# Double-buffering the x tiles: two SBUF buffers, earlier loads, and a re-ordered load, store and gather schedule around them

A Trainium2 kernel in raw Bass, reviewed for correctness before it was run.

## The reference

~~~python
import numpy as np
import jax
import jax.numpy as jnp
def _softmax(x, axis=-1):
    return jax.nn.softmax(x, axis=axis)
def _gelu(x):
    return jax.nn.gelu(x, approximate=True)
def _silu(x):
    return jax.nn.silu(x)
def _sigmoid(x):
    return jax.nn.sigmoid(x)
def _layernorm(x, axis=-1, eps=1e-05):
    m = jnp.mean(x, axis=axis, keepdims=True)
    v = jnp.var(x, axis=axis, keepdims=True)
    return (x - m) / jnp.sqrt(v + eps)
def _scatter_add(tgt, idx, src, axis=0):
    return tgt.at[idx].add(src)
def _segment_sum(src, seg, n):
    return jax.ops.segment_sum(src, seg, n)
kernel_name = 'mk_cond_resid_d4_seqx_r4_8ca259'
def setup_inputs(seed: int=0):
    np.random.seed(seed)
    _w = jnp.asarray
    def _rec_inputs():
        import jax
        import jax.numpy as jnp
        _rk = jax.random.key(seed)
        x = -0.000125 + 0.9999 * jax.random.normal(jax.random.fold_in(_rk, 1), (64, 64, 512), jnp.float32)
        _lenS = 64 - jax.random.randint(jax.random.fold_in(_rk, 7), (64,), 0, max(1, 64 // 4) + 1, jnp.int32)
        _lenS2 = 64 - jax.random.randint(jax.random.fold_in(_rk, 8), (64,), 0, max(1, 64 // 4) + 1, jnp.int32)
        itok_B_0_3 = jax.random.randint(jax.random.fold_in(_rk, 11), (64,), 0, 4, jnp.int32)
        itok_B_0_6 = jax.random.randint(jax.random.fold_in(_rk, 12), (64,), 0, 7, jnp.int32)
        itok_B_0_7 = jax.random.randint(jax.random.fold_in(_rk, 13), (64,), 0, 8, jnp.int32)
        itok_B_1_198 = jax.random.randint(jax.random.fold_in(_rk, 14), (64,), 1, 199, jnp.int32)
        return (x, itok_B_0_3, itok_B_0_6, itok_B_0_7, itok_B_1_198)
    x, itok_B_0_3, itok_B_0_6, itok_B_0_7, itok_B_1_198 = _rec_inputs()
    def _L0_cond_setup():
        import jax, jax.numpy as jnp
        import numpy as np
        B, S, D_IN, D_OUT, R, E = (8, 512, 512, 512, 16, 4)
        key = jax.random.key(seed)
        ks = jax.random.split(key, 7)
        x = jax.random.normal(ks[0], (B, S, D_IN), dtype=jnp.float32)
        W_base = jax.random.normal(ks[1], (D_OUT, D_IN), dtype=jnp.float32) * 0.02
        Wt = jax.random.normal(ks[2], (D_IN, D_IN), dtype=jnp.float32) * 0.02
        A = jax.random.normal(ks[3], (E, R, D_IN), dtype=jnp.float32) * 0.02
        B_w = jax.random.normal(ks[4], (E, D_OUT, R), dtype=jnp.float32) * 0.02
        Wp = jax.random.normal(ks[5], (D_OUT, D_OUT), dtype=jnp.float32) * 0.02
        scaling = jnp.ones((E,), dtype=jnp.float32)
        adapter_idx = jax.random.randint(ks[6], (B,), 0, E)
        return {'x': x, 'W_base': W_base, 'Wt': Wt, 'A': A, 'B_w': B_w, 'Wp': Wp, 'scaling': scaling, 'adapter_idx': adapter_idx}
    _L0_cond_all = _L0_cond_setup()
    _L0_cond_in = {k: v for k, v in _L0_cond_all.items() if k in ('W_base', 'Wt', 'A', 'B_w', 'Wp', 'scaling')}
    del _L0_cond_all
    def _L1_cond_setup():
        import jax, jax.numpy as jnp
        import numpy as np
        B, T, D_IN, D_OUT = (16, 512, 512, 512)
        N_ADAPTERS, RANK = (8, 16)
        key = jax.random.key(seed)
        k_x, k_w, k_a, k_b, k_s, k_idx = jax.random.split(key, 6)
        x = jax.random.normal(k_x, (B, T, D_IN), dtype=jnp.float32)
        W = jax.random.normal(k_w, (D_OUT, D_IN), dtype=jnp.float32) * (1.0 / np.sqrt(D_IN))
        A = jax.random.normal(k_a, (N_ADAPTERS, RANK, D_IN), dtype=jnp.float32) * 0.02
        Bm = jax.random.normal(k_b, (N_ADAPTERS, D_OUT, RANK), dtype=jnp.float32) * 0.02
        scalings = jnp.ones((N_ADAPTERS,), dtype=jnp.float32)
        adapter_idx = jax.random.randint(k_idx, (B,), 0, N_ADAPTERS, dtype=jnp.int32)
        return {'x': x, 'W': W, 'A': A, 'Bm': Bm, 'scalings': scalings, 'adapter_idx': adapter_idx}
    _L1_cond_all = _L1_cond_setup()
    _L1_cond_in = {k: v for k, v in _L1_cond_all.items() if k in ('W', 'A', 'Bm', 'scalings')}
    del _L1_cond_all
    def _L2_cond_setup():
        import jax, jax.numpy as jnp
        import numpy as np
        B, C, D, T, N_SUBJECTS = (128, 64, 64, 512, 8)
        key = jax.random.key(seed)
        kx, ks, kw = jax.random.split(key, 3)
        x = jax.random.normal(kx, (B, C, T), dtype=jnp.float32)
        subjects = jax.random.randint(ks, (B,), 0, N_SUBJECTS, dtype=jnp.int64)
        weights = jax.random.normal(kw, (N_SUBJECTS, C, D), dtype=jnp.float32) * (1.0 / C ** 0.5)
        return {'x': x, 'subjects': subjects, 'weights': weights}
    _L2_cond_all = _L2_cond_setup()
    _L2_cond_in = {k: v for k, v in _L2_cond_all.items() if k in ('weights',)}
    del _L2_cond_all
    def _L3_cond_setup():
        import jax, jax.numpy as jnp
        import numpy as np
        B, C, T = (128, 64, 512)
        S, D = (200, 64)
        key = jax.random.key(seed)
        k1, k2, k3 = jax.random.split(key, 3)
        x = jax.random.normal(k1, (B, C, T), dtype=jnp.float32)
        conditions = jax.random.randint(k2, (B,), 0, S, dtype=jnp.int64)
        weights = jax.random.normal(k3, (S, C, D), dtype=jnp.float32) / jnp.sqrt(jnp.float32(C))
        return {'x': x, 'conditions': conditions, 'weights': weights}
    _L3_cond_all = _L3_cond_setup()
    _L3_cond_in = {k: v for k, v in _L3_cond_all.items() if k in ('weights',)}
    del _L3_cond_all
    return {'x': x, 'itok_B_0_3': itok_B_0_3, 'itok_B_0_6': itok_B_0_6, 'itok_B_0_7': itok_B_0_7, 'itok_B_1_198': itok_B_1_198, 'L0_cond_W_base': _L0_cond_in['W_base'], 'L0_cond_Wt': _L0_cond_in['Wt'], 'L0_cond_A': _L0_cond_in['A'], 'L0_cond_B_w': _L0_cond_in['B_w'], 'L0_cond_Wp': _L0_cond_in['Wp'], 'L0_cond_scaling': _L0_cond_in['scaling'], 'L1_cond_W': _L1_cond_in['W'], 'L1_cond_A': _L1_cond_in['A'], 'L1_cond_Bm': _L1_cond_in['Bm'], 'L1_cond_scalings': _L1_cond_in['scalings'], 'L2_cond_weights': _L2_cond_in['weights'], 'L3_cond_weights': _L3_cond_in['weights']}
def reference(x, itok_B_0_3, itok_B_0_6, itok_B_0_7, itok_B_1_198, L0_cond_W_base, L0_cond_Wt, L0_cond_A, L0_cond_B_w, L0_cond_Wp, L0_cond_scaling, L1_cond_W, L1_cond_A, L1_cond_Bm, L1_cond_scalings, L2_cond_weights, L3_cond_weights):
    import jax
    import jax.numpy as jnp
    def _L0_cond_ref(x, W_base, Wt, A, B_w, Wp, scaling, adapter_idx):
        import jax, jax.numpy as jnp
        import numpy as np
        B, S, D_IN, D_OUT, R, E = (8, 512, 512, 512, 16, 4)
        base = jnp.einsum('bsi,oi->bso', x, W_base)
        h = jnp.einsum('bsi,ji->bsj', x, Wt)
        Ab = A[adapter_idx]
        Bb = B_w[adapter_idx]
        sc = scaling[adapter_idx]
        z = jnp.einsum('bsj,brj->bsr', h, Ab)
        l = jnp.einsum('bsr,bor->bso', z, Bb)
        lora_out = jnp.einsum('bso,po->bsp', l, Wp) * sc[:, None, None]
        return base + lora_out
    def _L1_cond_ref(x, W, A, Bm, scalings, adapter_idx):
        import jax, jax.numpy as jnp
        import numpy as np
        B, T, D_IN, D_OUT = (16, 512, 512, 512)
        N_ADAPTERS, RANK = (8, 16)
        H = jnp.einsum('btd,od->bto', x, W)
        A_b = A[adapter_idx]
        B_b = Bm[adapter_idx]
        s_b = scalings[adapter_idx]
        xa = jnp.einsum('btd,brd->btr', x, A_b)
        delta = jnp.einsum('btr,bor->bto', xa, B_b)
        delta = jax.lax.stop_gradient(delta * s_b[:, None, None])
        return H + delta
    def _L2_cond_ref(x, subjects, weights):
        import jax, jax.numpy as jnp
        import numpy as np
        B, C, D, T, N_SUBJECTS = (128, 64, 64, 512, 8)
        w = weights[subjects]
        out = jnp.einsum('bct,bcd->bdt', x, w)
        return out
    def _L3_cond_ref(x, conditions, weights):
        import jax, jax.numpy as jnp
        import numpy as np
        B, C, T = (128, 64, 512)
        S, D = (200, 64)
        w = weights[conditions]
        return jnp.einsum('bct,bcd->bdt', x, w)
    x = x + _L0_cond_ref(x, L0_cond_W_base, L0_cond_Wt, L0_cond_A, L0_cond_B_w, L0_cond_Wp, L0_cond_scaling, itok_B_0_3)
    x = x + _L1_cond_ref(x, L1_cond_W, L1_cond_A, L1_cond_Bm, L1_cond_scalings, itok_B_0_6)
    x = x + _L2_cond_ref(x, itok_B_0_7, L2_cond_weights)
    x = x + _L3_cond_ref(x, itok_B_1_198, L3_cond_weights)
    return x
_drawn_inputs = setup_inputs
def setup_inputs(seed=0):
    import zlib
    import numpy as np
    out = dict(_drawn_inputs(seed))
    spreads = {'L0_cond_scaling': (1.0, 0.6), 'L1_cond_scalings': (1.0, 0.6)}
    factors = {'L0_cond_Wt': 8.0,
     'L0_cond_A': 8.0,
     'L0_cond_B_w': 8.0,
     'L0_cond_Wp': 8.0,
     'L0_cond_W_base': 5.857}
    for name, (base, spread) in spreads.items():
        noise = np.random.default_rng([zlib.crc32(name.encode()), seed]).standard_normal(out[name].shape)
        drawn = base * np.exp(spread * noise) if base else spread * noise
        out[name] = jnp.asarray(drawn.astype(out[name].dtype))
    for name, factor in factors.items():
        out[name] = (out[name] * factor).astype(out[name].dtype)
    return out
~~~

## The kernel before

This version passed the check below.

Parts that the change does not touch are left out, as marked.

~~~python
from contextlib import ExitStack
import concourse.bass as bass
from concourse import mybir
ALU = mybir.AluOpType
ACT = mybir.ActivationFunctionType
F32 = mybir.dt.float32
F32R = mybir.dt.float32r
I32 = mybir.dt.int32
PART = 128
BATCH = 64
SEQ = 64
D = 512
RANK = 16
E0 = 4
E1 = 8
E2 = 8
E3 = 200
KC = D // PART
PAIRS = BATCH * SEQ // PART
QUAD = 4
QUADS = PAIRS // QUAD
W3_FIRST = 12
W3_TURN = 4
R0 = E0 * RANK
R1 = E1 * RANK
EF = E0 * E1
ZR = 4 * RANK
W2J = E2 * SEQ // PART
def wait(eng, sem, value):
    if not isinstance(value, int) or value > 0:
        eng.wait_ge(sem, value)
def build(nc, x, e0_ids, e1_ids, e2_ids, e3_ids, w_base, w_t, a0, b0, w_p, s0, w1, a1, b1, s1, w2, w3, out):
    ctx = ExitStack()
    with ctx:
        def sb(name, shape, dt=F32, of=ctx):
            return of.enter_context(nc.sbuf_tensor(name, shape, dt))
        def sem(name):
            return ctx.enter_context(nc.semaphore(name))
        v_table = nc.dram_tensor("v_table", [EF * RANK + R1, D], F32, kind="Internal").ap()
# ... lines 40 to 58 left out
        v_rows = sb("v_rows", [PART, 2, QUADS], I32)
        first = ExitStack()
        w1_sb = sb("w1_sb", [PART, KC, KC, PART], of=first)
        wp_sb = sb("wp_sb", [PART, KC, D], of=first)
        first.close()
        g01 = sb("g01", [PART, 2, KC, D], F32R)
        second = ExitStack()
# ... lines 66 to 91 left out
        gu1T = sb("gu1T", [PART, D])
        v1 = sb("v1", [PART, D])
        cross_sum = sb("cross_sum", [PART, R0])
        cross = sb("cross", [PART, 2, R0])
        v0g1_low = sb("v0g1_low", [R0, D])
        v0g1 = sb("v0g1", [PART, D])
        v_tab = sb("v_tab", [PART, E1 // 2, D])
        u_tab = sb("u_tab", [PART, KC, E0 + E1, RANK])
        w2T = sb("w2T", [PART, E2, SEQ])
        w3_all = sb("w3_all", [PART, PAIRS, SEQ])
        p_now = sb("p_now", [PART, QUAD, SEQ])
        w2_sel = sb("w2_sel", [PART, QUAD, SEQ])
        w3_now = sb("w3_now", [PART, QUAD, SEQ])
        w2_next = sb("w2_next", [PART, QUAD, SEQ])
        w3_next = sb("w3_next", [PART, QUAD, SEQ])
        x_raw = sb("x_raw", [PART, QUAD, D])
        z = sb("z", [PART, 2, SEQ])
        y_ps = ctx.enter_context(nc.psum_tensor("y_ps", [PART, QUAD, D], F32))
        o_ps = [ctx.enter_context(nc.psum_tensor(f"o_ps{n}", [PART, D], F32)) for n in range(QUAD)]
        bank = [y_ps[:, 0, :], y_ps[:, 1, :], y_ps[:, 2, :], o_ps[2][:, :],
                o_ps[0][:, :], o_ps[1][:, :], y_ps[:, 3, :], o_ps[3][:, :]]
        ones_set = sem("ones_set")
        ident_set = sem("ident_set")
        ident2_set = sem("ident2_set")
        ids_in, ids_f_set = sem("ids_in"), sem("ids_f_set")
        ids_spread, ids_set = sem("ids_spread"), sem("ids_set")
        a1_in = sem("a1_in")
        w1_in = [sem(f"w1_in{k}") for k in range(KC)]
        wb_in = [sem(f"wb_in{k}") for k in range(KC)]
        a0_in, wt_in = sem("a0_in"), sem("wt_in")
        wp_in = [sem(f"wp_in{h}") for h in range(2)]
# ... lines 123 to 134 left out
        w2_placed = sem("w2_placed")
        p_done, p_set = sem("p_done"), sem("p_set")
        x_in = [sem(f"x_in{h}") for h in range(2)]
        y_done, yh_set, yl_set = sem("y_done"), sem("yh_set"), sem("yl_set")
        yf_set = sem("yf_set")
        u_placed = sem("u_placed")
        z_done, z_set = sem("z_done"), sem("z_set")
        v_in = sem("v_in")
        v_done = sem("v_done")
        o_done, o_set, o_set_dve = sem("o_done"), sem("o_set"), sem("o_set_dve")
# ... lines 145 to 148 left out
        ORDER = {"g1_0": 0, "g1_0d": 2, "g1_1": 1, "g1_2": 2, "g1_3": 6, "wpT_0": 0, "wpT_1": 1, "wpT_2": 2, "wpT_3": 6,
                 "a1T": 0, "a0T": 2, "w2T": 1, "vu": 6, "vuT": 0, "gu1T": 2, "v1": 1, "cross": 6,
                 "gu1": 2, "v0g1": 6,
                 "g01_0": 4, "g01_1": 5, "v_0": 1, "v_1": 2, "v_2": 0, "v_3": 6, "g01_2": 3, "g01_3": 7}
        ACT_STEPS = ["g1_0", "g1_0d", "g1_1", "wb_high_1", "g1_2", "g1_3", "wpT_0", "wb_high_2", "wpT_2", "a1T", "wb_high_3",
                     "vu", "v0T", "gu1T", "v1", "vuT", "gu1", "v0g1", "v0g1_both",
                     "g01_0", "g01_1", "g01_2", "g01_3"]
        DVE_STEPS = ["wb_high_0", "wb_high_0d", "wb_low_0", "g1_0", "g1_0d", "g1_1", "wb_low_1", "g1_2", "g1_3",
                     "wpT_1", "wb_low_2", "wpT_3", "a0T", "a1T", "w2T_0", "w2T", "wb_low_3",
                     "vuT", "cross_lows", "cross", "cross_even", "cross_odd", "v0g1",
                     "v_2", "v_1", "v_3", "v_0",
                     "g01_0", "g01_1", "g01_2", "g01_3"]
        ACT_DONE = {name: n + 1 for n, name in enumerate(ACT_STEPS)}
        DVE_DONE = {name: n + 1 for n, name in enumerate(DVE_STEPS)}
        place = {name: n for n, name in enumerate(ORDER)}
        def y_of(u):
            at = D // 2 * (u % 2)
            return y_ps[:, u // 2 * 2:u // 2 * 2 + 2, at:at + D // 2].rearrange("p b (k t) -> p b k t", k=KC)
        p_bank = y_ps[:, 1, 0:QUAD * SEQ]
        last_halves = (o_ps[QUAD - 1][:, 0:D // 2], y_ps[:, 2, 0:D // 2])
        def y_count(i, u):
            return u + 1 if isinstance(i, int) and i == 0 else QUAD * i + (u + 2) % QUAD + 1
        def z_rows(u, b):
            at = SEQ // 2 * (2 * (u % 2) + (b + u // 2) % 2)
            return slice(at, at + SEQ // 2)
        def bank_of(name):
            return bank[ORDER[name]]
        block = ctx.enter_context(nc.Block())
        @block.sync
        def _(sp):
            w1_rows = w1.rearrange("(c p) (k d) -> p k c d", p=PART, d=PART)
            wb_rows = w_base.rearrange("(c p) d -> p c d", p=PART)
            wp_rows = w_p.rearrange("(c p) d -> p c d", p=PART)
            def load_wb(k):
# ... lines 183 to 185 left out
                if k < 2:
                    load_wb(k)
            for h in range(2):
                sp.dma_start(wp_sb[:, 2 * h:2 * h + 2, :], wp_rows[:, 2 * h:2 * h + 2, :]).then_inc(wp_in[h], 16)
            load_wb(2)
            sp.dma_start(a1_sb[:, :], a1.rearrange("f r d -> (f r) d")).then_inc(a1_in, 16)
            sp.dma_start(a0_sb[:, :], a0.rearrange("e r d -> (e r) d")).then_inc(a0_in, 16)
            sp.dma_start(w2_sb[:, :, :], w2.rearrange("e (a j) d -> (e a) j d", j=W2J)).then_inc(w2_in, 16)
            sp.dma_start(s0_sb[:, :], s0.partition_broadcast(PART)).then_inc(b0_in, 16)
            sp.dma_start(b0_sb[:, :, :, :], b0.rearrange("e (p s) r -> p e s r", s=KC)).then_inc(b0_in, 16)
            sp.dma_start(wt_sb[:, :, :], w_t.rearrange("(c p) d -> p c d", p=PART)).then_inc(wt_in, 16)
            load_wb(3)
            sp.dma_start(s1_sb[:, :], s1.partition_broadcast(PART)).then_inc(b1_in, 16)
            sp.dma_start(b1_sb[:, :, :, :], b1.rearrange("e (p s) r -> p e s r", s=KC)).then_inc(b1_in, 16)
            def load(i, h):
                if isinstance(i, int) and i < 2:
                    wait(sp, y_done, 2 * i * (h + 1))
                else:
                    wait(sp, y_done, QUAD * (i - 1) + QUAD - 2 * h)
                sp.dma_start(x_raw[:, 2 * h:2 * h + 2, :],
                             x_rows[:, bass.ds(QUAD * i + 2 * h, 2), :]).then_inc(x_in[h], 16)
            def store_last(u):
                if u % 2 == 1 and u < QUAD - 1:
                    sp.wait_ge(o_set_dve, 2 * (QUADS - 1) + 1)
                else:
                    sp.wait_ge(o_set, 2 * (QUADS - 1) + (u + 1) // 2 + 1)
                sp.dma_start(out_rows[:, PAIRS - QUAD + u, :], o_sb[:, u, :]).then_inc(o_out[u // 2], 16)
            def store(i, h):
                sp.wait_ge(o_set, 2 * i + h + 1)
                sp.wait_ge(o_set_dve, 2 * i + h + 1)
                sp.dma_start(out_rows[:, bass.ds(QUAD * i + 2 * h, 2), :],
                             o_sb[:, 2 * h:2 * h + 2, :]).then_inc(o_out[h], 16)
            for h in range(2):
                load(0, h)
            sp.wait_ge(setup_act, ACT_DONE["v1"])
            sp.dma_start(v_table[EF * RANK:, :], v1[:, :]).then_inc(table_out, 16)
            load(1, 0)
            for g in (2, 1, 3, 0):
                sp.wait_ge(setup_dve, DVE_DONE[f"v_{g}"])
                sp.dma_start(v_table[PART * g:PART * g + PART, :], v_tab[:, g, :]).then_inc(table_out, 16)
            load(1, 1)
            sp.wait_ge(v_in, 32)
            for h in (1, 0):
                load(2, h)
            store(0, 0)
            def turn(i, more=True):
                store(i - 1, 1)
                if more:
                    for h in (1, 0):
                        load(i + 2, h)
                store(i, 0)
            with sp.Fori(1, QUADS - 2) as i:
                turn(i)
            turn(QUADS - 2, more=False)
            store(QUADS - 2, 1)
            for u in range(QUAD - 1):
                store_last(u)
            for half in range(2):
                if half == 0:
                    sp.wait_ge(o_set_dve, 2 * QUADS)
                else:
                    sp.wait_ge(o_set, 2 * QUADS + 1)
                to = slice(D // 2 * half, D // 2 * half + D // 2)
                sp.dma_start(out_rows[:, PAIRS - 1, to], o_sb[:, QUAD - 1, to]).then_inc(o_out[1], 16)
            for h in range(2):
                sp.wait_ge(o_out[h], 16 * (QUADS - 1) + 32 + 16 * h)
        @block.gpsimd
        def _(pool):
            nc.gpsimd.memset(ident[:, :], 0.0).then_inc(ones_set, 1)
            nc.gpsimd.iota(lane[:, :], pattern=[[0, PAIRS]], base=0, channel_multiplier=1).then_inc(iota_set, 1)
# ... lines 256 to 262 left out
            nc.gpsimd.affine_select(out=owner[:, :], in_=owner[:, :], compare_op=ALU.is_ge, fill=0.0,
                                    base=RANK - 1, pattern=[[RANK, E1]], channel_multiplier=-1).then_inc(ident_set, 1)
            def gather_w3(pairs):
                for j in pairs:
                    pool.indirect_dma_start(
                        out=w3_all[:, j, :], out_offset=None, in_=w3_flat,
                        in_offset=bass.IndirectOffsetOnAxis(ap=w3_rows[:, j:j + 1], axis=0)
                    ).then_inc(w3_in[min(j // QUAD, 2)] if j < W3_FIRST else w3_more, 16)
            def fetch_v(i):
                wait(pool, v_done, 2 * QUAD * i)
                for h in range(2):
                    pool.indirect_dma_start(
                        out=v_sel[:, h, :], out_offset=None, in_=v_table,
                        in_offset=bass.IndirectOffsetOnAxis(ap=v_rows[:, h, i:i + 1], axis=0)
                    ).then_inc(v_in, 16)
            def place_u(i, h):
                code = pool.value_load(ef_code2[0:1, bass.ds(QUAD // 2 * i + h, 1)], min_val=0, max_val=(E0 * E1) ** 4 - 1)
                for u in range(2):
                    for b in range(2):
                        at = 5 * (2 * u + b)
                        for part, e in ((0, (code >> at) & (E0 - 1)), (1, ((code >> (at + 2)) & (E1 - 1)) + E0)):
                            nc.gpsimd.tensor_copy(
                                u_sel[2 * h + u][:, :, b, RANK * part:RANK * part + RANK],
                                u_tab[:, :, bass.ds(e, 1), :].rearrange("p k a r -> p k (a r)")
                            ).then_inc(u_placed, 1)
# ... lines 288 to 293 left out
                blk = w1_sb[:, k, k, :]
                nc.gpsimd.tensor_tensor(blk, blk, ident[:, :], ALU.add).then_inc(w1_plus, 1)
                if k < 2:
                    plus_wb(k)
            pool.wait_ge(rows_set, 1)
            gather_w3(range(0, 1))
            plus_wb(2)
            gather_w3(range(1, 5))
            plus_wb(3)
            gather_w3(range(5, W3_FIRST - 1))
            pool.wait_ge(code_set, 1)
            pool.wait_ge(setup_act, ACT_DONE["gu1"])
            for h in range(2):
                place_u(0, h)
            gather_w3(range(W3_FIRST - 1, W3_FIRST))
            def gather_turn(i):
                first = W3_FIRST + W3_TURN * i
                if first < PAIRS:
                    wait(pool, w3_more, 16 * W3_TURN * i)
                    gather_w3(range(first, first + W3_TURN))
            pool.wait_ge(z_done, 1)
            place_u(1, 0)
            pool.wait_ge(y_done, QUAD)
            pool.wait_ge(table_out, 16 * (1 + E1 // 2))
            pool.wait_ge(v_rows_set, 4)
            fetch_v(0)
            pool.wait_ge(z_done, 2)
            place_u(1, 1)
            pool.wait_ge(y_done, 2 * QUAD)
            gather_turn(0)
            fetch_v(1)
            for i in range(1, QUADS - 1):
                pool.wait_ge(z_done, i + 2)
                place_u(i + 1, 0)
                fetch_v(i + 1)
                gather_turn(i)
                place_u(i + 1, 1)
        @block.scalar
        def _(act):
            for n, t in enumerate((e0_ids, e1_ids, e2_ids, e3_ids)):
                act.dma_start(ids_row[:, n, :], t.partition_broadcast(1)).then_inc(ids_in, 16)
            def read(name, dst, src):
                act.wait_ge(setup_ps, place[name] + 1)
                nc.scalar.activation(dst, src, ACT.Copy).then_inc(setup_act, 1)
            def high(dst, src):
                nc.scalar.activation(dst, src, ACT.Copy).then_inc(setup_act, 1)
            def high_wb(k):
# ... lines 341 to 365 left out
            def high_y(i, u):
                act.wait_ge(yf_set, y_count(i, u))
                wait(act, o_done, QUAD * (i - 1) + u + 1)
                nc.scalar.activation(yy[u][:, :, 0, :], y_all[u][:, :, :], ACT.Copy).then_inc(yh_set, 1)
            def copy_p(i):
                act.wait_ge(p_done, 2 * QUAD * (i + 1))
                wait(act, y_done, QUAD * i)
                nc.scalar.activation(p_now[:, :, :], p_bank.rearrange("p (n d) -> p n d", d=SEQ),
                                     ACT.Copy).then_inc(p_set, 1)
            def copy_half_z(h):
                act.wait_ge(z_done, h + 1)
                nc.scalar.activation(z[:, h, :], y_ps[:, 0, SEQ * h:SEQ * h + SEQ], ACT.Copy).then_inc(z_set, 1)
            def copy_z(i, bank):
                act.wait_ge(z_done, i + 2)
                act.wait_ge(v_done, 2 * QUAD * i)
                nc.scalar.activation(z[:, :, :], bank[:, 0:2 * SEQ].rearrange("p (h t) -> p h t", h=2),
                                     ACT.Copy).then_inc(z_set, 1)
            def copy_out(i, u, by=None):
                if by is None:
                    act.wait_ge(o_done, QUAD * i + u + 1)
                else:
                    act.wait_ge(v_done, by)
                wait(act, o_out[u // 2], 16 * i)
                nc.scalar.activation(o_sb[:, u, :], o_ps[u][:, :], ACT.Copy).then_inc(o_set, 1)
            def turn(i, more=True):
                if more:
                    copy_p(i + 1)
                high_y(i, 3)
                copy_z(i, o_ps[0] if more else y_ps[:, 0, :])
                if more:
                    high_y(i + 1, 0)
                    copy_out(i, 0)
# ... lines 398 to 419 left out
            for u in (0, 2):
                copy_out(0, u, by=2 * QUAD)
            turn(1)
            with act.Fori(2, QUADS - 1) as i:
                turn(i)
            turn(QUADS - 1, more=False)
            copy_out(QUADS - 1, 0, by=2 * QUAD * QUADS)
            copy_out(QUADS - 1, 2)
# ... lines 428 to 431 left out
        def _(dve):
# ... lines 433 to 448 left out
            def find_row_shift():
# ... lines 450 to 453 left out
                for g in range(4):
                    rows = slice(2 * RANK * g, 2 * RANK * g + 2 * RANK)
                    link(nc.vector.scalar_tensor_tensor(
                        out=row_shift[rows, :], in0=is_e[rows, :], scalar=float(RANK - EF * RANK), in1=lane[rows, 0:1],
                        op0=ALU.mult, op1=ALU.add))
                    link(nc.vector.tensor_scalar(row_shift[rows, :], row_shift[rows, :],
                                                 float(EF * RANK - RANK - 2 * RANK * g), None, ALU.add))
            def find_v_rows():
# ... lines 462 to 467 left out
                for g in range(4):
                    rows = slice(2 * RANK * g, 2 * RANK * g + 2 * RANK)
                    step = 5 - 2 * (g % 2)
                    pick = ef_ids[rows, 2, :].rearrange("p (i c) -> p c i", i=QUADS)[:, g:g + step + 1:step]
                    nc.vector.scalar_tensor_tensor(
                        out=v_rows[rows, :, :], in0=pick, scalar=float(RANK),
                        in1=row_shift[rows, :].unsqueeze(2).to_broadcast([2 * RANK, 2, QUADS]),
                        op0=ALU.mult, op1=ALU.add).then_inc(v_rows_set, 1)
            def scale(n, b_in, b_sb, b_by, s_sb):
# ... lines 477 to 489 left out
            def low_wb(k):
                if k == 0:
                    dve.wait_ge(setup_dve, DVE_DONE["wb_high_0d"])
                    nc.vector.tensor_tensor(wb[:, 1, 0, :], wb_sb[:, 0, :], wb[:, 0, 0, :].bitcast(F32),
                                            ALU.subtract).then_inc(setup_dve, 1)
                else:
                    low(wb[:, 1, k, :], wb_sb[:, k, :], wb[:, 0, k, :], f"wb_high_{k}")
            def low_g1(k):
# ... lines 498 to 516 left out
            dve.wait_ge(ids_spread, 1)
            nc.vector.tensor_copy(ids[:, :, :].rearrange("p n b -> p (n b)"), y_ps[:, 3, 0:4 * BATCH]).then_inc(ids_set, 1)
            dve.wait_ge(ids_set, 1)
            find_w3_rows()
# ... lines 521 to 554 left out
            def copy_y(i, u):
                dve.wait_ge(y_done, QUAD * i + (QUAD if (u >= 2) == (isinstance(i, int) and i == 0) else 2))
                wait(dve, z_done, u // 2 + 1 if isinstance(i, int) and i == 1 else i + 1 if not isinstance(i, int) or i > 1 else 0)
                wait(dve, yl_set, QUAD * (i - 1) + u + 1)
                nc.vector.tensor_copy(y_all[u][:, :, :].rearrange("p k (b t) -> p b k t", b=2),
                                      y_of(u)).then_inc(yf_set, 1)
            def low_y(i, u):
                dve.wait_ge(yh_set, QUAD * i + u + 1)
                wait(dve, o_done, QUAD * (i - 1) + u + 1)
                nc.vector.tensor_tensor(yy[u][:, :, 1, :], y_all[u][:, :, :],
                                        yy[u][:, :, 0, :].bitcast(F32), ALU.subtract).then_inc(yl_set, 1)
            def add_w3(i, to=w3_now):
                if isinstance(i, int) and i < 3:
                    dve.wait_ge(w3_in[i], 16 * QUAD if i < 2 else 16 * (W3_FIRST - 2 * QUAD))
                else:
                    dve.wait_ge(w3_more, 16 * W3_TURN * (i - 2))
                if to is w3_now:
                    wait(dve, p_done, 2 * QUAD * i)
                nc.vector.tensor_tensor(to[:, :, :], w3_all[:, bass.ds(QUAD * i, QUAD), :], ident2[:, :].unsqueeze(1).to_broadcast([PART, QUAD, SEQ]),
                                        ALU.add).then_inc(w3_plus, 1)
            def load_g(i):
                return dve.value_load(g_code[0:1, bass.ds(i, 1)], min_val=0, max_val=E2 ** (2 * QUAD) - 1)
            def place_w2(i, to=w2_sel, code=None, pairs=range(QUAD)):
                if to is w2_sel:
                    wait(dve, p_done, 2 * QUAD * i)
                if code is None:
                    code = load_g(i)
# ... lines 582 to 588 left out
            def copy_out(i, u, by=None):
                if by is None:
                    dve.wait_ge(o_done, QUAD * i + u + 1)
                else:
                    dve.wait_ge(v_done, by)
                wait(dve, o_out[u // 2], 16 * i)
                nc.vector.tensor_copy(o_sb[:, u, :], o_ps[u][:, :]).then_inc(o_set_dve, 1)
            def turn(i, ahead=True, more=True):
                copy_out(i - 1, 3)
                low_y(i, 3)
# ... lines 599 to 655 left out
            copy_out(0, 1, by=2 * QUAD)
            turn(1)
            with dve.Fori(2, QUADS - 2) as i:
                turn(i)
            turn(QUADS - 2, ahead=False)
            turn(QUADS - 1, ahead=False, more=False)
            copy_out(QUADS - 1, 1)
            dve.wait_ge(o_done, PAIRS)
# ... lines 664 to 666 left out
        def _(pe):
            def free_bank(name):
# ... lines 669 to 674 left out
                if last in DVE_DONE:
                    pe.wait_ge(setup_dve, DVE_DONE[last])
            def mm(dst, lhsT, rhs, start, stop):
                return nc.tensor.matmul(dst, lhsT, rhs, start=start, stop=stop)
            def gu1T_part(chunks):
                for k in chunks:
                    for a, b in ((0, 0), (0, 1), (1, 0)):
                        last = mm(bank_of("gu1T"), a1T[:, a, k, :], wb[:, b, k, :],
                                  k == 0 and a == b == 0, k == KC - 1 and a == 1)
                return last
            def flip(name, src, chunks, rows=PART):
                for k in range(chunks):
                    last = nc.tensor.transpose(bank_of(name)[:, rows * k:rows * k + rows],
                                               src[:, PART * k:PART * k + PART], ident[0:rows, 0:rows])
                last.then_inc(setup_ps, 1)
            def g01_part(k, t, parts):
                for a, b in parts:
                    last = mm(bank_of(f"g01_{t}"), wb[:, a, k, PART * t:PART * t + PART], g1[:, b, k, :],
                              k == 0 and a == b == 0, k == KC - 1 and a == 1)
                return last
            def g01_high():
                pe.wait_ge(setup_act, ACT_DONE["g1_0d"])
# ... lines 697 to 701 left out
            def g01_step(k, blocks=range(KC)):
                pe.wait_ge(setup_dve, max(DVE_DONE["g1_0d" if k == 0 else f"g1_{k}"], DVE_DONE[f"wb_low_{k}"]))
                for t in blocks:
                    last = g01_part(k, t, ((0, 1), (1, 0)) if k == 0 else ((0, 0), (0, 1), (1, 0)))
                    if k == KC - 1:
                        last.then_inc(setup_ps, 1)
            def keep_warm(count):
                for _ in range(count):
                    nc.tensor.transpose(o_ps[3][:, 0:PART], ident[:, :], ident[:, :])
            pe.wait_ge(ident_set, 1)
            keep_warm(9)
# ... lines 713 to 728 left out
            pe.wait_ge(ids_f_set, 2)
            mm(y_ps[:, 3, 0:4 * BATCH], ones_row[:, :], ids_f[:, :, :].rearrange("p n b -> p (n b)"),
               True, True).then_inc(ids_spread, 1)
            flip_w1(2)
# ... lines 733 to 761 left out
            for s in range(KC):
                mm(bank_of("vu")[0:R0, :], b0_now[:, s, :, :].rearrange("p e r -> p (e r)"), wpT[:, s, :],
                   s == 0, s == KC - 1)
                last = mm(bank_of("vu")[R0:, :], a0T[:, s, :], wt_sb[:, s, :], s == 0, s == KC - 1)
            last.then_inc(setup_ps, 1)
            free_bank("gu1T")
# ... lines 768 to 782 left out
            for k in range(KC):
                both = (0, v0T[:, k, :, :].rearrange("p h r -> p (h r)"), 2 * R0)
                high = (1, v0T[:, k, 0, :], R0)
                for a, rhs, n in ((high, both) if k == KC - 1 else (both, high)):
                    last = mm(bank_of("cross")[:, 0:n], a1T[:, a, k, :], rhs, k == 0 and a == 0, k == KC - 1 and a == 0)
            last.then_inc(setup_ps, 1)
            free_bank("gu1")
            pe.wait_ge(setup_act, ACT_DONE["gu1T"])
            flip("gu1", gu1T, KC)
            def token_ready(i):
                pe.wait_ge(w2_placed, 2 * QUAD * (i + 1))
                pe.wait_ge(w3_plus, i + 1)
            def token_mix(i):
                w2_of, w3_of = (w2_next, w3_next) if isinstance(i, int) and i == 1 else (w2_sel, w3_now)
                for u in range(QUAD):
                    for b in range(2):
                        rows = slice(SEQ * b, SEQ * b + SEQ)
                        mm(p_bank[rows, SEQ * u:SEQ * u + SEQ], w2_of[rows, u, :], w3_of[rows, u, :],
                           True, True).then_inc(p_done, 1)
            def mix_ready(i, h):
                pe.wait_ge(x_in[h], 16 * (i + 1))
                pe.wait_ge(p_set, i + 1)
            def mix(h):
                for u in range(2 * h, 2 * h + 2):
                    for k in range(KC):
                        for half in range(2):
                            to = slice(SEQ * half, SEQ * half + SEQ)
                            col = D // 2 * (u % 2) + SEQ * k
                            d = PART * k + SEQ * half
                            for b in range(2):
                                rows = slice(SEQ * b, SEQ * b + SEQ)
                                last = mm(y_ps[to, 2 * h + b, col:col + SEQ], x_raw[rows, u, d:d + SEQ], p_now[rows, u, :],
                                          True, True)
                    last.then_inc(y_done, 1)
            def apply(i, u, first=False, behind_v=False, ready=None):
                pe.wait_ge(yl_set, QUAD * i + u + 1)
                for k in range(KC):
                    if first:
                        pe.wait_ge(setup_dve, DVE_DONE[f"g01_{k}"])
                    mm(o_ps[u][:, :], yy[u][:, k, 0, :], g01[:, 0, k, :], k == 0 and not behind_v, False)
                    mm(o_ps[u][:, :], yy[u][:, k, 0, :], g01[:, 1, k, :], False, False)
                    if k == KC - 1 and ready is not None:
                        ready()
                    last = mm(o_ps[u][:, :], yy[u][:, k, 1, :], g01[:, 0, k, :], False, behind_v and k == KC - 1)
                last.then_inc(o_done, 1)
            def v_ready(i):
                pe.wait_ge(z_set, i + 2)
                pe.wait_ge(v_in, 16 * 2 * (i + 1))
                wait(pe, o_set, 2 * i)
                wait(pe, o_set_dve, 2 * i)
            def add_v(opened, whole=QUAD):
                for u in range(QUAD):
                    for b in range(2):
                        rows, to = z_rows(u, b), slice(SEQ * b, SEQ * b + SEQ)
                        if u >= whole:
                            mm(last_halves[0][to, :], z[rows, u // 2, :], v_sel[rows, u // 2, 0:D // 2], True, False)
                            mm(last_halves[1][to, :], z[rows, u // 2, :], v_sel[rows, u // 2, D // 2:], True, False).then_inc(v_done, 1)
                            continue
                        mm(o_ps[u][to, :], z[rows, u // 2, :], v_sel[rows, u // 2, :],
                           u >= opened, u < opened).then_inc(v_done, 1)
            def place_ready(i):
                pe.wait_ge(u_placed, 4 * QUAD * (i + 1))
            def next_ready(i):
                pe.wait_ge(yf_set, QUAD * i + QUAD)
                token_ready(i + 1)
            def reduce(bank, h, ready=None):
                for k in range(KC):
                    if k == KC - 1 and ready is not None:
                        ready()
                    for u in range(2 * h, 2 * h + 2):
                        for b in range(2):
                            done = mm(bank[z_rows(u, b), SEQ * h:SEQ * h + SEQ], u_sel[u][:, k, b, :],
                                      y_all[u][:, k, SEQ * b:SEQ * b + SEQ], k == 0, k == KC - 1)
                return done
            def burst(i):
                token_mix(i + 1)
                place_ready(i)
                for h in range(2):
                    pe.wait_ge(x_in[h], 16 * (i + 2))
                pe.wait_ge(o_set, 2 * i - 1)
                reduce(o_ps[0], 0)
                reduce(o_ps[0], 1, lambda: pe.wait_ge(p_set, i + 2)).then_inc(z_done, 1)
                mix(1)
                mix(0)
                v_ready(i)
                add_v(0)
            def outputs(i, ready=None):
                for u in range(QUAD):
                    apply(i, u, behind_v=True, ready=ready if u == QUAD - 1 else None)
            pe.wait_ge(setup_act, ACT_DONE["v1"])
            token_ready(0)
            token_mix(0)
            free_bank("v0g1")
            pe.wait_ge(setup_dve, DVE_DONE["g1_3"])
            for k in range(KC):
                both = (0, v0T[:, k, :, :].rearrange("p h r -> p (h r)"), PART)
                high = (1, v0T[:, k, 0, :], R0)
                for b, lhsT, n in ((high, both) if k == KC - 1 else (both, high)):
                    last = mm(bank_of("v0g1")[0:n, :], lhsT, g1[:, b, k, :], k == 0 and b == 0, k == KC - 1 and b == 0)
            last.then_inc(setup_ps, 1)
            pe.wait_ge(setup_act, ACT_DONE["gu1"])
            mix_ready(0, 0)
            mix(0)
            g01_step(3, range(0, 2))
            pe.wait_ge(yf_set, 2)
            pe.wait_ge(setup_dve, DVE_DONE["cross_odd"])
            for g in range(E1 // 2):
                free_bank(f"v_{g}")
            for g in range(E1 // 2):
                rows = slice(2 * RANK * g, 2 * RANK * g + 2 * RANK)
                mm(bank_of(f"v_{g}"), cross[rows, :, :].rearrange("p f r -> p (f r)"), v1[rows, :],
                   True, True).then_inc(setup_ps, 1)
            g01_step(3, range(2, KC))
            pe.wait_ge(u_placed, 4 * 2)
            pe.wait_ge(setup_dve, DVE_DONE["v_2"])
            reduce(y_ps[:, 0, :], 0).then_inc(z_done, 1)
            mix_ready(0, 1)
            pe.wait_ge(setup_dve, DVE_DONE["v_3"])
            mix(1)
            token_ready(1)
            pe.wait_ge(setup_dve, DVE_DONE["v_0"])
            token_mix(1)
            for u in range(2):
                apply(0, u, first=True)
            pe.wait_ge(yf_set, QUAD)
            place_ready(0)
            pe.wait_ge(z_set, 1)
            reduce(y_ps[:, 0, :], 1).then_inc(z_done, 1)
            mix_ready(1, 1)
            mix(1)
            mix_ready(1, 0)
            pe.wait_ge(z_set, 2)
            mix(0)
            apply(0, 2, first=True)
            v_ready(0)
            add_v(3)
            apply(0, 3, behind_v=True, ready=lambda: next_ready(1))
            burst(1)
            with pe.Fori(1, QUADS - 2) as i:
                outputs(i, lambda: next_ready(i + 1))
                burst(i + 1)
            outputs(QUADS - 2)
            pe.wait_ge(yf_set, QUAD * QUADS)
            place_ready(QUADS - 1)
            reduce(y_ps[:, 0, :], 0)
            reduce(y_ps[:, 0, :], 1).then_inc(z_done, 1)
            pe.wait_ge(o_set, 2 * (QUADS - 1))
            apply(QUADS - 1, 0)
# ... lines 931 to 935 left out
            for half in range(2):
                to = slice(D // 2 * half, D // 2 * half + D // 2)
                for k in range(KC):
                    for a, g in ((0, 0), (0, 1), (1, 0)):
                        last = mm(last_halves[half], yy[QUAD - 1][:, k, a, :], g01[:, g, k, to],
                                  False, k == KC - 1 and a == 1)
                last.then_inc(o_done, 1)
_INS = ['x', 'itok_B_0_3', 'itok_B_0_6', 'itok_B_0_7', 'itok_B_1_198',
        'L0_cond_W_base', 'L0_cond_Wt', 'L0_cond_A', 'L0_cond_B_w', 'L0_cond_Wp', 'L0_cond_scaling',
        'L1_cond_W', 'L1_cond_A', 'L1_cond_Bm', 'L1_cond_scalings', 'L2_cond_weights', 'L3_cond_weights']
def kernel(**inputs):
    import numpy as _np
    import concourse.bacc as _bacc
    from concourse import mybir as _mybir
    from concourse.bass_utils import run_bass_kernel_spmd as _run
    nc = _bacc.Bacc("TRN2", target_bir_lowering=False, num_devices=1)
    arrays, args = {}, []
    for name in _INS:
        a = _np.ascontiguousarray(inputs[name])
        arrays[f"in_{name}_dram"] = a
        args.append(nc.dram_tensor(f"in_{name}_dram", a.shape, _mybir.dt.from_np(a.dtype), kind="ExternalInput").ap())
    args.append(nc.dram_tensor("out_dram", (BATCH, SEQ, D), F32, kind="ExternalOutput").ap())
    build(nc, *args)
    r = _run(nc, [arrays], core_ids=[0])
    return r.results[0]["out_dram"]
~~~

## The change

The single `x_raw` staging tile becomes `x_even` and `x_odd`, so the x loads of the first four turns no longer wait for the preceding turn's token mixing to release the buffer. Loads 0 and 1 are issued back to back at start-up, and loads 2 and 3 follow as soon as their buffer is free. The steady loop keeps using one buffer. Stores move to the end of each sync turn, the PE waits for x later inside `burst`, and one group of w3 gathers is split around `fetch_v(1)` so the V rows arrive sooner.

~~~diff
--- before.py
+++ after.py
@@ -103,9 +103,10 @@
         w2_sel = sb("w2_sel", [PART, QUAD, SEQ])
         w3_now = sb("w3_now", [PART, QUAD, SEQ])
         w2_next = sb("w2_next", [PART, QUAD, SEQ])
         w3_next = sb("w3_next", [PART, QUAD, SEQ])
-        x_raw = sb("x_raw", [PART, QUAD, D])
+        x_even = sb("x_even", [PART, QUAD, D])
+        x_odd = sb("x_odd", [PART, QUAD, D])
         z = sb("z", [PART, 2, SEQ])
         y_ps = ctx.enter_context(nc.psum_tensor("y_ps", [PART, QUAD, D], F32))
         o_ps = [ctx.enter_context(nc.psum_tensor(f"o_ps{n}", [PART, D], F32)) for n in range(QUAD)]
         bank = [y_ps[:, 0, :], y_ps[:, 1, :], y_ps[:, 2, :], o_ps[2][:, :],
@@ -163,8 +164,10 @@
         place = {name: n for n, name in enumerate(ORDER)}
         def y_of(u):
             at = D // 2 * (u % 2)
             return y_ps[:, u // 2 * 2:u // 2 * 2 + 2, at:at + D // 2].rearrange("p b (k t) -> p b k t", k=KC)
+        def x_of(i):
+            return x_even if isinstance(i, int) and i in (0, 2) else x_odd
         p_bank = y_ps[:, 1, 0:QUAD * SEQ]
         last_halves = (o_ps[QUAD - 1][:, 0:D // 2], y_ps[:, 2, 0:D // 2])
         def y_count(i, u):
             return u + 1 if isinstance(i, int) and i == 0 else QUAD * i + (u + 2) % QUAD + 1
@@ -197,13 +200,14 @@
             load_wb(3)
             sp.dma_start(s1_sb[:, :], s1.partition_broadcast(PART)).then_inc(b1_in, 16)
             sp.dma_start(b1_sb[:, :, :, :], b1.rearrange("e (p s) r -> p e s r", s=KC)).then_inc(b1_in, 16)
             def load(i, h):
-                if isinstance(i, int) and i < 2:
-                    wait(sp, y_done, 2 * i * (h + 1))
+                if isinstance(i, int) and i < 4:
+                    if i >= 2:
+                        sp.wait_ge(y_done, 2 * h + 2 if i == 2 else 2 * QUAD - 2 * h)
                 else:
-                    wait(sp, y_done, QUAD * (i - 1) + QUAD - 2 * h)
-                sp.dma_start(x_raw[:, 2 * h:2 * h + 2, :],
+                    sp.wait_ge(y_done, QUAD * (i - 1) + QUAD - 2 * h)
+                sp.dma_start(x_of(i)[:, 2 * h:2 * h + 2, :],
                              x_rows[:, bass.ds(QUAD * i + 2 * h, 2), :]).then_inc(x_in[h], 16)
             def store_last(u):
                 if u % 2 == 1 and u < QUAD - 1:
                     sp.wait_ge(o_set_dve, 2 * (QUADS - 1) + 1)
@@ -214,31 +218,32 @@
                 sp.wait_ge(o_set, 2 * i + h + 1)
                 sp.wait_ge(o_set_dve, 2 * i + h + 1)
                 sp.dma_start(out_rows[:, bass.ds(QUAD * i + 2 * h, 2), :],
                              o_sb[:, 2 * h:2 * h + 2, :]).then_inc(o_out[h], 16)
-            for h in range(2):
-                load(0, h)
+            for i in range(2):
+                for h in range(2):
+                    load(i, h)
             sp.wait_ge(setup_act, ACT_DONE["v1"])
             sp.dma_start(v_table[EF * RANK:, :], v1[:, :]).then_inc(table_out, 16)
-            load(1, 0)
             for g in (2, 1, 3, 0):
                 sp.wait_ge(setup_dve, DVE_DONE[f"v_{g}"])
                 sp.dma_start(v_table[PART * g:PART * g + PART, :], v_tab[:, g, :]).then_inc(table_out, 16)
-            load(1, 1)
-            sp.wait_ge(v_in, 32)
+            for h in range(2):
+                load(2, h)
             for h in (1, 0):
-                load(2, h)
+                load(3, h)
             store(0, 0)
+            store(0, 1)
             def turn(i, more=True):
-                store(i - 1, 1)
                 if more:
                     for h in (1, 0):
                         load(i + 2, h)
                 store(i, 0)
-            with sp.Fori(1, QUADS - 2) as i:
+                store(i, 1)
+            turn(1, more=False)
+            with sp.Fori(2, QUADS - 2) as i:
                 turn(i)
             turn(QUADS - 2, more=False)
-            store(QUADS - 2, 1)
             for u in range(QUAD - 1):
                 store_last(u)
             for half in range(2):
                 if half == 0:
@@ -305,13 +310,13 @@
             pool.wait_ge(setup_act, ACT_DONE["gu1"])
             for h in range(2):
                 place_u(0, h)
             gather_w3(range(W3_FIRST - 1, W3_FIRST))
-            def gather_turn(i):
+            def gather_turn(i, part=range(W3_TURN)):
                 first = W3_FIRST + W3_TURN * i
                 if first < PAIRS:
                     wait(pool, w3_more, 16 * W3_TURN * i)
-                    gather_w3(range(first, first + W3_TURN))
+                    gather_w3(first + n for n in part)
             pool.wait_ge(z_done, 1)
             place_u(1, 0)
             pool.wait_ge(y_done, QUAD)
             pool.wait_ge(table_out, 16 * (1 + E1 // 2))
@@ -319,10 +324,11 @@
             fetch_v(0)
             pool.wait_ge(z_done, 2)
             place_u(1, 1)
             pool.wait_ge(y_done, 2 * QUAD)
-            gather_turn(0)
+            gather_turn(0, range(0, 2))
             fetch_v(1)
+            gather_turn(0, range(2, W3_TURN))
             for i in range(1, QUADS - 1):
                 pool.wait_ge(z_done, i + 2)
                 place_u(i + 1, 0)
                 fetch_v(i + 1)
@@ -801,18 +807,18 @@
                            True, True).then_inc(p_done, 1)
             def mix_ready(i, h):
                 pe.wait_ge(x_in[h], 16 * (i + 1))
                 pe.wait_ge(p_set, i + 1)
-            def mix(h):
+            def mix(i, h):
                 for u in range(2 * h, 2 * h + 2):
                     for k in range(KC):
                         for half in range(2):
                             to = slice(SEQ * half, SEQ * half + SEQ)
                             col = D // 2 * (u % 2) + SEQ * k
                             d = PART * k + SEQ * half
                             for b in range(2):
                                 rows = slice(SEQ * b, SEQ * b + SEQ)
-                                last = mm(y_ps[to, 2 * h + b, col:col + SEQ], x_raw[rows, u, d:d + SEQ], p_now[rows, u, :],
+                                last = mm(y_ps[to, 2 * h + b, col:col + SEQ], x_of(i)[rows, u, d:d + SEQ], p_now[rows, u, :],
                                           True, True)
                     last.then_inc(y_done, 1)
             def apply(i, u, first=False, behind_v=False, ready=None):
                 pe.wait_ge(yl_set, QUAD * i + u + 1)
@@ -856,15 +862,17 @@
                 return done
             def burst(i):
                 token_mix(i + 1)
                 place_ready(i)
-                for h in range(2):
-                    pe.wait_ge(x_in[h], 16 * (i + 2))
                 pe.wait_ge(o_set, 2 * i - 1)
+                def x_ready():
+                    pe.wait_ge(p_set, i + 2)
+                    for h in range(2):
+                        pe.wait_ge(x_in[h], 16 * (i + 2))
                 reduce(o_ps[0], 0)
-                reduce(o_ps[0], 1, lambda: pe.wait_ge(p_set, i + 2)).then_inc(z_done, 1)
-                mix(1)
-                mix(0)
+                reduce(o_ps[0], 1, x_ready).then_inc(z_done, 1)
+                mix(i + 1, 1)
+                mix(i + 1, 0)
                 v_ready(i)
                 add_v(0)
             def outputs(i, ready=None):
                 for u in range(QUAD):
@@ -881,9 +889,9 @@
                     last = mm(bank_of("v0g1")[0:n, :], lhsT, g1[:, b, k, :], k == 0 and b == 0, k == KC - 1 and b == 0)
             last.then_inc(setup_ps, 1)
             pe.wait_ge(setup_act, ACT_DONE["gu1"])
             mix_ready(0, 0)
-            mix(0)
+            mix(0, 0)
             g01_step(3, range(0, 2))
             pe.wait_ge(yf_set, 2)
             pe.wait_ge(setup_dve, DVE_DONE["cross_odd"])
             for g in range(E1 // 2):
@@ -897,9 +905,9 @@
             pe.wait_ge(setup_dve, DVE_DONE["v_2"])
             reduce(y_ps[:, 0, :], 0).then_inc(z_done, 1)
             mix_ready(0, 1)
             pe.wait_ge(setup_dve, DVE_DONE["v_3"])
-            mix(1)
+            mix(0, 1)
             token_ready(1)
             pe.wait_ge(setup_dve, DVE_DONE["v_0"])
             token_mix(1)
             for u in range(2):
@@ -908,12 +916,12 @@
             place_ready(0)
             pe.wait_ge(z_set, 1)
             reduce(y_ps[:, 0, :], 1).then_inc(z_done, 1)
             mix_ready(1, 1)
-            mix(1)
+            mix(1, 1)
             mix_ready(1, 0)
             pe.wait_ge(z_set, 2)
-            mix(0)
+            mix(1, 0)
             apply(0, 2, first=True)
             v_ready(0)
             add_v(3)
             apply(0, 3, behind_v=True, ready=lambda: next_ready(1))
~~~

## The check

The check is the build for the chip, then a run in the instruction-level simulator with its race detector on. The run must end, and the outputs must be finite and agree with the reference within bounds. The ways it can end:

A. it passes
B. a data race: two accesses to the same memory (SBUF, PSUM or DRAM) that nothing orders, a PSUM bank conflict among them
C. a semaphore race: a wait that different increments can meet, or an increment or clear that is not ordered with a wait and can change what the wait sees
D. deadlock or hang: instructions wait on each other for ever, whether the build finds the cycle, the simulator stops, or the run times out
E. NaN or inf turns up in an output or on the way
F. wrong values: finite, but they differ from the reference by more than the check allows
G. a read of memory that was never written or still holds another tile's data, or an access out of bounds
H. the build refuses the kernel: no space, an operand or instruction that the hardware rules do not allow, or a check of the builder such as low-precision accumulation
I. the chip stops the program with an error

## The review, before the run

`QUADS` is 8, so x is loaded for turns 0 to 7, each in halves h = 0 and 1.

**Buffer choice.** `x_of` gives even, odd, even, odd for the integer turns 0 to 3. It gives `x_odd` for every loop expression, which covers turns 4 to 7. On the PE, `mix(0,·)`, `mix(1,·)` and `burst(1)`, which calls `mix(2,·)`, are integers. The `Fori(1, 6)` loop calls `burst(i + 1)`, so it mixes turns 3 to 7 from `x_odd`. The two sides agree.

**Overwrite of x buffers (WAR).** The order of `y_done` is mix(0,0)=2, mix(0,1)=4, mix(1,1)=6, mix(1,0)=8, then h=1 before h=0 in every later turn.
- load(2,h) waits for 2h+2, that is 2 and 4: safe for `x_even`.
- load(3,h) waits for 8−2h, that is 6 and 8: safe for `x_odd`.
- load(j,h) for j ≥ 4 waits for 4j−2h, exactly the end of mix(j−1,h): safe.

**Arrival of x (RAW).** This is the place that deserves the least trust. Every load of a half increments the same semaphore, `.then_inc(x_in[h], 16)`, and the PE waits with `pe.wait_ge(x_in[h], 16 * (i + 1))`.

Before the change, load(1,h) first waited for `y_done` 2 or 4. Those counts come from mix(0,h), which had itself waited for `x_in[h]` ≥ 16. Only one increment of 16 per half was therefore ever outstanding.

Now the sync engine runs `for i in range(2): for h in range(2): load(i, h)`, and for i < 2 `load` has no wait at all. load(0,0) and load(1,0) are both in flight on `x_in[0]`. `mix_ready(0, 0)` asks for 16 out of a possible 32.

A DMA completion is up to 16 separate engine increments. The Trainium skill's "DMA: Bandwidth & Descriptors" page says a later DMA's early completions can fill an earlier one's count, and that one issuing queue does not give FIFO completion. Eight engines finishing both loads also make 16, while the other eight have not written their share of `x_even`.

The overlap recurs twice:
- load(2,0) needs only `y_done` ≥ 2, which says nothing about load(1,0). The wait for 32 in `mix_ready(1, 0)` can then be met by load(2,0). The same holds for h=1.
- load(3,1) needs `y_done` ≥ 6, which does not cover load(2,1). The wait for 48 in `burst(1)` can be met by load(3,1).

From load(4) on, the wait on mix(j−1,h) restores the ordering.

The rest of the kernel avoids this pattern. `w1_in`, `wb_in` and `wp_in` have one semaphore per piece. `gather_turn` waits for `w3_more` at the whole previous total, although `w3_all` has a distinct slot per pair and needs no WAR wait. `fetch_v` waits for `v_done` before reusing `v_in`. A shared in-flight `x_in[h]` is new.

**Other semaphores.**
- `w3_more`: the split `gather_turn(0, …)` still issues four gathers, total 64. add_w3(3) and gather_turn(1) wait for the full 64. Safe.
- `o_out`: `copy_out` waits for 16·i before `o_sb` is rewritten. The stores still cover 0 to 6 plus the last turn. Safe.
- `v_in` and `table_out`: totals unchanged.

**Deadlock.** load(3,0) now precedes store(0,0) and needs `y_done` = 8. mix(1,0) reaches that without any store. load(4) still follows store(1,1), as before. The second half of the gather follows `fetch_v(1)`, whose `v_done` ≥ 8 comes from add_v(3); add_w3(3) itself needs token_mix(2), which is later. No cycle found.

**Late x wait in `burst`.** `x_ready` runs in the second `reduce`, before either `mix`. The reduces read `y_all` and `u_sel`, not x. Safe.

**Space.** The extra buffer costs 8 KiB per partition. A rough sum of the visible tensors plus guesses for the hidden ones stays below about 190 KiB of 208. `x_odd` lies above the old `x_raw`, which was already loaded without a wait, so an overlay clash is unlikely.

**Numerics, shapes and uninitialised reads.** The arithmetic is unchanged, and both buffers are written before use if the semaphore count is trusted.

Chances: A 16%, B 6%, C 71%, D 2%, E 0.5%, F 1%, G 1%, H 2%, I 0.5%.
Forecast: C

## The result

The version failed with a semaphore race.

~~~text
SemaphoreRace: PE (I-3310) waits for semaphore $143 x_in0 >= 16, which can be met by SP (I-70) (incremented it to 16) and also by SP (I-72) (incremented it to 32): on hardware the wait may pass after either.
~~~

## The repair

A later version passed the same check. Against the failing version:

~~~diff
--- before.py
+++ after.py
@@ -129,19 +129,20 @@
         w3_plus = sem("w3_plus")
         setup_ps = sem("setup_ps")
         setup_act = sem("setup_act")
         setup_dve = sem("setup_dve")
         table_out = sem("table_out")
         iota_set, code_step, code_set, rows_set = sem("iota_set"), sem("code_step"), sem("code_set"), sem("rows_set")
         v_rows_set = sem("v_rows_set")
         w2_placed = sem("w2_placed")
         p_done, p_set = sem("p_done"), sem("p_set")
-        x_in = [sem(f"x_in{h}") for h in range(2)]
+        x_even_in = [sem(f"x_even_in{h}") for h in range(2)]
+        x_odd_in = [sem(f"x_odd_in{h}") for h in range(2)]
         y_done, yh_set, yl_set = sem("y_done"), sem("yh_set"), sem("yl_set")
         yf_set = sem("yf_set")
         u_placed = sem("u_placed")
         z_done, z_set = sem("z_done"), sem("z_set")
         v_in = sem("v_in")
         v_done = sem("v_done")
         o_done, o_set, o_set_dve = sem("o_done"), sem("o_set"), sem("o_set_dve")
         o_out = [sem(f"o_out{h}") for h in range(2)]
         x_rows = x.rearrange("(n b) s d -> n (b s) d", b=2).rearrange("n p d -> p n d")
@@ -161,18 +162,22 @@
                      "g01_0", "g01_1", "g01_2", "g01_3"]
         ACT_DONE = {name: n + 1 for n, name in enumerate(ACT_STEPS)}
         DVE_DONE = {name: n + 1 for n, name in enumerate(DVE_STEPS)}
         place = {name: n for n, name in enumerate(ORDER)}
         def y_of(u):
             at = D // 2 * (u % 2)
             return y_ps[:, u // 2 * 2:u // 2 * 2 + 2, at:at + D // 2].rearrange("p b (k t) -> p b k t", k=KC)
         def x_of(i):
             return x_even if isinstance(i, int) and i in (0, 2) else x_odd
+        def x_in(i, h):
+            if isinstance(i, int) and i in (0, 2):
+                return x_even_in[h], 16 * (i // 2 + 1)
+            return x_odd_in[h], 16 if isinstance(i, int) and i == 1 else 16 * (i - 1)
         p_bank = y_ps[:, 1, 0:QUAD * SEQ]
         last_halves = (o_ps[QUAD - 1][:, 0:D // 2], y_ps[:, 2, 0:D // 2])
         def y_count(i, u):
             return u + 1 if isinstance(i, int) and i == 0 else QUAD * i + (u + 2) % QUAD + 1
         def z_rows(u, b):
             at = SEQ // 2 * (2 * (u % 2) + (b + u // 2) % 2)
             return slice(at, at + SEQ // 2)
         def bank_of(name):
             return bank[ORDER[name]]
@@ -201,19 +206,19 @@
             sp.dma_start(s1_sb[:, :], s1.partition_broadcast(PART)).then_inc(b1_in, 16)
             sp.dma_start(b1_sb[:, :, :, :], b1.rearrange("e (p s) r -> p e s r", s=KC)).then_inc(b1_in, 16)
             def load(i, h):
                 if isinstance(i, int) and i < 4:
                     if i >= 2:
                         sp.wait_ge(y_done, 2 * h + 2 if i == 2 else 2 * QUAD - 2 * h)
                 else:
                     sp.wait_ge(y_done, QUAD * (i - 1) + QUAD - 2 * h)
                 sp.dma_start(x_of(i)[:, 2 * h:2 * h + 2, :],
-                             x_rows[:, bass.ds(QUAD * i + 2 * h, 2), :]).then_inc(x_in[h], 16)
+                             x_rows[:, bass.ds(QUAD * i + 2 * h, 2), :]).then_inc(x_in(i, h)[0], 16)
             def store_last(u):
                 if u % 2 == 1 and u < QUAD - 1:
                     sp.wait_ge(o_set_dve, 2 * (QUADS - 1) + 1)
                 else:
                     sp.wait_ge(o_set, 2 * (QUADS - 1) + (u + 1) // 2 + 1)
                 sp.dma_start(out_rows[:, PAIRS - QUAD + u, :], o_sb[:, u, :]).then_inc(o_out[u // 2], 16)
             def store(i, h):
                 sp.wait_ge(o_set, 2 * i + h + 1)
                 sp.wait_ge(o_set_dve, 2 * i + h + 1)
@@ -800,19 +805,19 @@
                 pe.wait_ge(w3_plus, i + 1)
             def token_mix(i):
                 w2_of, w3_of = (w2_next, w3_next) if isinstance(i, int) and i == 1 else (w2_sel, w3_now)
                 for u in range(QUAD):
                     for b in range(2):
                         rows = slice(SEQ * b, SEQ * b + SEQ)
                         mm(p_bank[rows, SEQ * u:SEQ * u + SEQ], w2_of[rows, u, :], w3_of[rows, u, :],
                            True, True).then_inc(p_done, 1)
             def mix_ready(i, h):
-                pe.wait_ge(x_in[h], 16 * (i + 1))
+                pe.wait_ge(*x_in(i, h))
                 pe.wait_ge(p_set, i + 1)
             def mix(i, h):
                 for u in range(2 * h, 2 * h + 2):
                     for k in range(KC):
                         for half in range(2):
                             to = slice(SEQ * half, SEQ * half + SEQ)
                             col = D // 2 * (u % 2) + SEQ * k
                             d = PART * k + SEQ * half
                             for b in range(2):
@@ -861,19 +866,19 @@
                                       y_all[u][:, k, SEQ * b:SEQ * b + SEQ], k == 0, k == KC - 1)
                 return done
             def burst(i):
                 token_mix(i + 1)
                 place_ready(i)
                 pe.wait_ge(o_set, 2 * i - 1)
                 def x_ready():
                     pe.wait_ge(p_set, i + 2)
                     for h in range(2):
-                        pe.wait_ge(x_in[h], 16 * (i + 2))
+                        pe.wait_ge(*x_in(i + 1, h))
                 reduce(o_ps[0], 0)
                 reduce(o_ps[0], 1, x_ready).then_inc(z_done, 1)
                 mix(i + 1, 1)
                 mix(i + 1, 0)
                 v_ready(i)
                 add_v(0)
             def outputs(i, ready=None):
                 for u in range(QUAD):
                     apply(i, u, behind_v=True, ready=ready if u == QUAD - 1 else None)
~~~

## Why

**The lines.** After the change the sync engine runs `for i in range(2):` / `for h in range(2):` / `load(i, h)`. Inside `load`, the branch `if isinstance(i, int) and i < 4:` waits only `if i >= 2:`. All four start-up loads therefore go out with no wait between them. Each ends in `.then_inc(x_in[h], 16)`, whichever buffer it fills, so load(0,0) and load(1,0) can be in flight together on one semaphore.

**The message.** The PE waits on `x_in[0]` with these values:
- 16 in `mix_ready(0, 0)`
- 32 in `mix_ready(1, 0)`
- 48 in `burst(1)`, then 64 and up in the loop

Only `mix_ready(0, 0)` waits for 16, so it is the wait I-3310. The increments to 16 and 32 come from the first two h = 0 loads. Issue order load(0,0), load(0,1), load(1,0) fits the numbers I-70 and I-72 with one load between them. Nothing orders load(1,0) after the wait, so either load can raise the count that meets it. A pass at 16 does not prove that `x_even` has been filled.

**Why the earlier version was clean.** There, load(1,h) first waited for `y_done` 2 or 4. Those counts come from mix(0,h), which had already waited for `x_in[h]` ≥ 16. load(2,h) waited for 8 − 2h, so mix(1,h) came first. At most one load per half was outstanding. The wait on `y_done` was written to protect the single buffer from overwriting, but it also separated the increments. The second buffer made the overwrite wait unnecessary, and removing it removed the separation.

**The same overlap later.** load(2,0) waits for `y_done` 2, which does not cover load(1,0). load(3,h) waits for mix(1,h), which does not cover load(2,h). By the code, the waits for 32 and 48 are open in the same way. The tool named only the wait for 16. Whether it would have flagged the others is not run.

**The repair.** `x_in` becomes `x_even_in` and `x_odd_in`, one semaphore per buffer and half. The function `x_in(i, h)` returns the semaphore and its target; `load`, `mix_ready` and `x_ready` all use it.
- **Even:** load 0 brings 16 and load 2 brings 32. load(2,h) waits for `y_done` 2h + 2, the end of mix(0,h), which waited for 16 on this same semaphore.
- **Odd:** load 1 brings 16. Load i ≥ 3 brings 16·(i − 1): 32 for turn 3, up to 96 for turn 7. load(3,h) waits for 8 − 2h, the end of mix(1,h). load(j,h) for j ≥ 4 waits for 4j − 2h, the end of mix(j−1,h).

Each semaphore now has at most one load outstanding, and the wait that frees the buffer again orders the next increment behind the previous wait. This cures the race: a count now proves that the buffer about to be read has landed. The prefetch is kept.

Every line of the repair belongs to this. It leaves alone the re-ordered stores, the split `gather_turn(0, ...)`, the later x wait in `burst` and the removed `sp.wait_ge(v_in, 32)`. The repaired version passed with all of them, so none is a second fault that the check finds.

**Not settled.** No run shows how far apart the loads finish, or whether the outputs would have been wrong. Restoring the earlier version's `y_done` waits on load(1,h), load(2,h) and load(3,h) would also order the increments, at the cost of the prefetch; that is not run.

## On a chip

It could do harm: the Trainium skill's "DMA: Bandwidth & Descriptors" page says that two DMAs in flight on one semaphore can fill each other's count, and reports partitions of a landed chunk still reading stale in a trn2 test. The PE could then mix parts of an x buffer that had not arrived and give wrong values with no error. This rests on that page and the code; no chip run of this kernel is shown, and how often the timing would allow it is unknown.

## The review in hindsight

The review was right, and named the very wait and the pair of loads in the tool's message. The deciding step was to ask what the deleted wait on load(1,h) had ordered besides the reuse of the buffer: "Only one increment of 16 per half was therefore ever outstanding." It checked the overwrite hazard first, found it closed by the remaining `y_done` waits, and still went on to the arrival side, where `for i in range(2): for h in range(2): load(i, h)` leaves 16 out of a possible 32.

One small gap: for the wait of 48 it names only load(3,1) against load(2,1). The h = 0 pair is open as well, since `y_done` 8 from mix(1,0) does not cover load(2,0).

## What to carry to other kernels

When a second buffer lets a wait be dropped, list everything that wait ordered: it may also have kept the increments of a shared DMA semaphore apart. For each wait on a DMA count, ask whether a DMA beyond that count on the same semaphore can be issued before the wait has passed, by an engine that is not ordered after the counted ones; if it can, the count does not say which transfer landed. Give each in-flight buffer its own semaphore, and recompute the targets for each buffer's own sequence of loads.
